# A change to a kernel

A Trainium2 kernel in raw Bass. Each change is traced through the code before it is run; then its result is given, and at the end why.

## The inputs

From the reference program:

~~~python
kernel_name = 'mk_hybrid_d1_jaxref_r8_20dd0f'
~~~

The reference program's inputs, by name, type and shape:

~~~text
L0_attn_a_x: float32 [16, 256, 128]
L0_attn_a_Wq: float32 [128, 128]
L0_attn_a_bq: float32 [128]
L0_attn_a_Wk: float32 [128, 128]
L0_attn_a_bk: float32 [128]
L0_attn_a_Wv: float32 [128, 128]
L0_attn_a_bv: float32 [128]
L0_attn_a_Wo: float32 [128, 128]
L0_attn_a_bo: float32 [128]
L0_attn_b_c_attn_w: float32 [128, 384]
L0_attn_b_c_attn_b: float32 [384]
L0_attn_b_c_proj_w: float32 [128, 128]
L0_attn_b_c_proj_b: float32 [128]
L0_ffn_gate_w: float32 [64, 128]
L0_ffn_gate_bias: float32 [64]
L0_ffn_Wg: float32 [64, 88, 128]
L0_ffn_Wu: float32 [64, 88, 128]
L0_ffn_Wd: float32 [64, 128, 88]
L0_ffn_Sg: float32 [176, 128]
L0_ffn_Su: float32 [176, 128]
L0_ffn_Sd: float32 [128, 176]
~~~

## The kernel

This version passes the check below. Parts that the changes do not touch are left out, as marked.

~~~python
from contextlib import ExitStack
import numpy as np
import concourse.bass as bass
from concourse import mybir
F32 = mybir.dt.float32
F32R = mybir.dt.float32r
F16 = mybir.dt.float16
BF16 = mybir.dt.bfloat16
I32 = mybir.dt.int32
ACT = mybir.ActivationFunctionType
ALU = mybir.AluOpType
AX = mybir.AxisListType
P = 128
D = 128
BATCH, SEQ = 16, 256
TOKENS = BATCH * SEQ
TILE = 512
NTILES = TOKENS // TILE
# ... lines 19 to 21 left out
EXPERTS, INNER = 64, 88
GROUPS, GSIZE, TOP_GROUPS = 8, 8, 4
ROUTED = EXPERTS * INNER
SHARED = 2 * INNER
SHARED_UNITS = 2
# ... lines 27 to 31 left out
PAIRS = NSUBS // 2
U32 = mybir.dt.uint32
RUN = 4
TAIL = 2 * P
HALF = P // 2
SLOTS = 5
LOCAL = 304
LOCAL_PAD = 320
TILE_RUNS = 32
MTILES = 368
MGROUPS = MTILES // 4
DUMP = MTILES * TILE_RUNS
# ... lines 44 to 47 left out
UNITS = SHARED_UNITS * NTILES
EARLY = 8
UNIT = 8
XS, WS, HS, TS = 64.0, 16.0, 16.0, 64.0
GUW = 4 * INNER
YS = 16.0
ROUND = 12582912.0
FAR = 1024
# ... lines 56 to 106 left out
def layernorm(nc, g, tag, logits, ins=None, masks=False):
    with ExitStack() as ctx:
        def sb(n, s, d=F32): return ctx.enter_context(nc.sbuf_tensor(f"{tag}_{n}", s, d))
# ... lines 110 to 115 left out
        centred, squared, var_ready, log_ready, rstd_ready, normed, hi_ready, lo_ready = (
# ... lines 117 to 206 left out
        def _(dve):
            if first:
                dve.wait_ge(flow_hi, 1)
                dve.scalar_tensor_tensor(w16[:, 1, :], g.wqkv_a[:], WS, w16[:, 0, :], ALU.mult, ALU.subtract).then_inc(flow_lo, 1)
            for n in range(NTILES + 1):
# ... lines 212 to 221 left out
                if n < NTILES:
                    dve.wait_ge(rstd_ready, n + 1)
                    dve.wait_ge(centred, n + 1)
                    if n >= 3:
                        dve.wait_ge(hi_ready, n - 2)
                        dve.wait_ge(lo_ready, n - 2)
                    dve.tensor_tensor(xn[:, n % 3, :], centre[n % C], rstd[:, n % 2, :], ALU.mult).then_inc(normed, 1)
                if n >= 1:
# ... lines 230 to 233 left out
                    dve.scalar_tensor_tensor(g.xl[:, at], xn[:, m % 3, :], XS, g.xh[:, at], ALU.mult, ALU.subtract).then_inc(lo_ready, 1)
            if first:
                dve.wait_ge(bias_sum, 1)
                dve.tensor_tensor(g.bo_sum[:], g.bank[5][:, 0:1], g.bo_b[:], ALU.add).then_inc(weights_lo, 1)
        @block.gpsimd
        def _(pool):
            steps = [0]
            def then(ins):
                steps[0] += 1
                ins.then_inc(made, 1)
                pool.wait_ge(made, steps[0])
            for m in range(NTILES):
# ... lines 246 to 252 left out
                pool.tensor_scalar(g.xh[:, m * TILE:(m + 1) * TILE], xn[:, m % 3, :], XS, None, ALU.mult).then_inc(hi_ready, 1)
def routing(nc, g, tag):
    with ExitStack() as ctx:
        def sb(n, s, d=F32): return ctx.enter_context(nc.sbuf_tensor(f"{tag}_{n}", s, d))
# ... lines 257 to 270 left out
        need = sb("need", [P, GROUPS])
        top8 = sb("top8", [P, NSUBS, 8])
# ... lines 273 to 289 stand in the diff
        def _(act):
            for k in range(4):
                act.activation(scores[:, k * 512:(k + 1) * 512], g.bank[4 + k], ACT.Sigmoid,
                               scale=1.0 / (XS * WS)).then_inc(scored, 1)
            def turned_rows(k):
                act.wait_ge(turned, k + 1)
                act.activation(g.xw[:, 4 * k:4 * k + 4, :].rearrange("p b c -> p (b c)"), g.bank[k % 2].bitcast(F16),
                               ACT.Copy).then_inc(copied, 1)
# ... lines 298 to 313 stand in the diff
                for k in range(PAIRS // 2):
                    q = half * PAIRS // 2 + k
                    act.activation(g.place[:, q, :], ps_rank[:, k, :], ACT.Identity, bias=start4[:, q:q + 1]).then_inc(place_ready, 1)
            for u in range(UNITS):
# ... lines 318 to 345 stand in the diff
            def link(ins):
                steps[0] += 1
                ins.then_inc(chain, 1)
                dve.wait_ge(chain, steps[0])
# ... lines 350 to 356 stand in the diff
            c3 = choice[:].rearrange("p (s e) -> p s e", e=EXPERTS)
# ... lines 358 to 383 left out
            link(dve.tensor_tensor(beat4, by4[:, :, 1, :].unsqueeze(2).to_broadcast(shape),
# ... lines 385 to 391 stand in the diff
            link(dve.tensor_tensor(beat2, by2[:, :, 1, :].unsqueeze(2).to_broadcast(shape),
                                   by2[:, :, 0, :].unsqueeze(3).to_broadcast(shape), ALU.is_gt))
            for k in range(2):
                link(dve.tensor_tensor(a2[:, :, 0, :], a2[:, :, 0, :], beat2[:, :, :, k], ALU.add))
                link(dve.tensor_tensor(a2[:, :, 1, :], a2[:, :, 1, :], beat2[:, :, k, :], ALU.subtract))
# ... lines 397 to 399 left out
            link(dve.tensor_tensor(a1[:, :, 0], a1[:, :, 0], beat1, ALU.add))
# ... lines 401 to 406 stand in the diff
                link(dve.tensor_tensor(by_group[:, groups, :], by_group[:, groups, :],
                                       chosen[:, groups].unsqueeze(2).to_broadcast([P, n, GSIZE]), ALU.mult))
                blocks = range(half * PAIRS, (half + 1) * PAIRS)
# ... lines 410 to 423 stand in the diff
            dve.tensor_scalar(g.runs[:], g.runs[:], ROUND, None, ALU.subtract).then_inc(runs_ready, 1)
# ... lines 425 to 441 stand in the diff
                if k >= 2:
                    pe.wait_ge(copied, k - 1)
                out = g.bank[k % 2].bitcast(F16)
# ... lines 445 to 449 left out
            def gate(u):
                v, c = divmod(u, SHARED_UNITS)
                x = slice(v * TILE, (v + 1) * TILE)
                if u < 2:
                    pe.wait_ge(scored, 2 * u + 2)
                for ps, a, free in ((ps_gate[u % 2], 0, silu_done), (ps_up[u % 2], 2 * INNER, up_copied)):
                    if u >= 2:
                        pe.wait_ge(free, u - 1)
                    w_hi, w_lo = g.sgu[:, c, a:a + INNER], g.sgu[:, c, a + INNER:a + 2 * INNER]
                    pe.matmul(ps[0:INNER, :], w_hi, g.xh[:, x], start=True, stop=False)
                    pe.matmul(ps[0:INNER, :], w_hi, g.xl[:, x], start=False, stop=False)
                    m = pe.matmul(ps[0:INNER, :], w_lo, g.xh[:, x], start=False, stop=True)
# ... lines 462 to 475 stand in the diff
                    q = half * PAIRS // 2 + k
                    m = pe.matmul(ps_count[:, q:q + 1], picked[:, q * P:(q + 1) * P], g.ones16[:, 0:1], start=True, stop=True)
                return m
            def rank(half):
# ... lines 480 to 486 stand in the diff
                m.then_inc(ranked, 1)
# ... lines 488 to 507 stand in the diff
        sem = g.sems(tag)
        N = NSUBS * EXPERTS
        scores, picked, runs, before, ends = g.scores, g.picked, g.runs, g.before, g.ends
# ... lines 511 to 516 stand in the diff
        both, first, used = (summed[:, k, :] for k in range(3))
# ... lines 518 to 529 left out
        latest = sb("latest", [P, CHUNKS, TILE_RUNS])
# ... lines 531 to 542 stand in the diff
        hi, lo = (halves[:, h, :, :].rearrange("p q m -> p (q m)") for h in range(2))
        ps_z = [g.bank[0][:, 0:LOCAL], g.bank[5][:, 0:LOCAL]]
        ps_rows = [g.psum[:, 512:1536], g.psum[:, 1536:2560]]
        small = g.bank[6]
# ... lines 547 to 550 left out
        ps_found = g.bank[7][:, 0:PAIRS * 8].rearrange("p (q h c two) -> p q h c two", h=2, c=2, two=2)
        ps_table = g.bank[7][:, P:P + CHUNKS * 2 * NSUBS]
        ps_origin = g.bank[7][:, 384:384 + CHUNKS * TILE_RUNS]
        ps_wT = g.bank[7].bitcast(F16)
        K = SLOTS * PAIRS
        SMALL_PRODUCT, TILE0_PRODUCT, PASSED_PRODUCT, TABLE_PRODUCT, FOUND_PRODUCT, ORIGIN_PRODUCT = range(1, 7)
        block = ctx.enter_context(nc.Block())
        @block.sync
# ... lines 559 to 565 stand in the diff
                else:
                    for h in range(2):
                        at = (2 * q + h) * LOCAL_PAD + TAIL
                        sp.dma_start(g.x_table[at:at + HALF, :], sent[h * HALF:(h + 1) * HALF, c, :]).then_inc(written[c], 16)
            for c in range(4):
                sp.wait_ge(written[c], 16 * PAIRS)
            sp.wait_ge(written[4], 32 * PAIRS)
        @block.tensor
# ... lines 574 to 593 stand in the diff
                            m = pe.matmul(ps_rows[k % 2][:, at], pick[:, b % 4, j, c * P:(c + 1) * P], g.xw[:, b, :],
                                          start=True, stop=True)
                        else:
                            for h in range(2):
                                a = b - 1 + h
                                m = pe.matmul(ps_rows[k % 2][h * HALF:(h + 1) * HALF, at], pick[:, a % 4, j, TAIL:LOCAL_PAD],
                                              g.xw[:, a, :], start=True, stop=True)
                    m.then_inc(rows_ready, 1)
            def weights_turned(r):
                h, u = divmod(r, 2)
                if h == 0:
                    pe.wait_ge(hi_ready, 1)
                else:
                    pe.wait_ge(lo_ready, 1)
                if r == 0:
                    pe.wait_ge(origin_ready, 1)
                    pe.wait_ge(looked, 1)
                else:
                    pe.wait_ge(wT_copied, r)
                for k in range(8):
                    m = pe.transpose(ps_wT[:, k * P:(k + 1) * P], halves[:, h, 8 * u + k, :], g.ident16[:])
                m.then_inc(wT_ready, 1)
            def aside(b):
                if b == 1:
                    pe.wait_ge(tiles_ready, 1)
                    pe.matmul(ps_tile0, g.earlier[:], tiles[:], start=True, stop=True).then_inc(product_ready, 1)
                elif b == 4:
                    pe.wait_ge(passed_ready, 1)
                    pe.matmul(ps_passed, g.ones16[0:EXPERTS, 0:1], passed[:], start=True, stop=True).then_inc(product_ready, 1)
                elif b == 8:
# ... lines 624 to 629 left out
                    m.then_inc(product_ready, 1)
                elif b == 12:
                    pe.wait_ge(parts_ready, 1)
                    pe.wait_ge(table_copied, 1)
                    pe.wait_ge(owner_ready, PAIRS - EARLY)
                    for q in range(PAIRS):
                        for c in range(2):
                            pe.matmul(ps_found[:, q, :, c, :], g.owner[:, q, c * P:(c + 1) * P], parts[:, q, :, :], start=True, stop=True)
                    for q in range(PAIRS):
                        for h in range(2):
                            half = slice(h * EXPERTS, (h + 1) * EXPERTS)
                            m = pe.matmul(ps_tail[half, q, :], g.owner[half, q, TAIL:LOCAL_PAD], parts[half, q, h, :], start=True, stop=True)
                    m.then_inc(product_ready, 1)
                elif b == 22:
# ... lines 644 to 647 left out
                                          latest[:, k, :], g.ident[:].rearrange("p (s i) -> p i s", i=4)[:, i, :], start=True, stop=True)
# ... lines 649 to 663 stand in the diff
            def weights_taken(r):
                h, u = divmod(r, 2)
                act.wait_ge(wT_ready, r + 1)
                if r == 0:
                    act.wait_ge(lo_ready, 1)
# ... lines 669 to 674 stand in the diff
                act.activation(sent[:, c, :], ps_rows[k % 2], ACT.Copy).then_inc(sent_act, 1)
                if k == 40:
                    act.wait_ge(weighed, 1)
                    act.activation(hi, scores[:], ACT.Copy).then_inc(hi_ready, 1)
# ... lines 679 to 682 left out
        def _(pool):
            pool.iota(spot_i[:], pattern=[[TILE_RUNS * P, CHUNKS], [1, TILE_RUNS]], base=0, channel_multiplier=TILE_RUNS).then_inc(spot_ready, 1)
            pool.tensor_tensor(scores[:], picked[:], scores[:], ALU.mult).then_inc(masked, 1)
# ... lines 686 to 691 stand in the diff
            for k in range(CHUNKS):
                pool.wait_ge(compared, k + 1)
                pool.tensor_tensor(seen[:], seen[:], table[:, k, 1, :].unsqueeze(1).to_broadcast(shape), ALU.mult).then_inc(seen_ready, 1)
            pool.wait_ge(hi_ready, 1)
            pool.tensor_tensor(lo, scores[:], hi, ALU.subtract).then_inc(lo_ready, 1)
        @block.vector
        def _(dve):
            steps = [0]
            def link(ins):
                steps[0] += 1
                ins.then_inc(chain, 1)
                dve.wait_ge(chain, steps[0])
# ... lines 704 to 719 stand in the diff
                    link(dve.tensor_copy(summed[:], ps_summed))
# ... lines 721 to 723 left out
                    dve.tensor_scalar(tiles[:], tiles[:], ROUND, None, ALU.subtract).then_inc(tiles_ready, 1)
                elif b == 1:
                    link(dve.tensor_tensor(base[:], upto[:], both, ALU.subtract))
                    link(dve.tensor_tensor(base[:], first, base[:], ALU.add))
                    link(dve.tensor_tensor(over[:], g.local_run[:, 4:5].to_broadcast([P, PAIRS]), used, ALU.is_ge))
                    link(dve.tensor_scalar(over[:], over[:], 65536.0, g.local_run[:, 4:5], ALU.mult, ALU.add))
                elif b == 2:
                    dve.wait_ge(tiles_ready, 1)
                    dve.wait_ge(product_ready, TILE0_PRODUCT)
                    dve.tensor_copy(tile0[:], ps_tile0)
                    link(dve.tensor_tensor(tile1[:], ps_tile0, tiles[:], ALU.add))
                    dve.tensor_scalar(passed[:], g.ramp[0:EXPERTS, :], tile1[0:EXPERTS, 0:1], None, ALU.is_ge).then_inc(passed_ready, 1)
# ... lines 736 to 754 left out
                elif b == 6:
                    dve.wait_ge(product_ready, PASSED_PRODUCT)
# ... lines 757 to 771 left out
                elif b == 9:
                    dve.wait_ge(product_ready, TABLE_PRODUCT)
                    dve.tensor_copy(table[:].rearrange("p k w b -> p (k w b)"), ps_table).then_inc(table_copied, 1)
                elif b == 13:
                    dve.wait_ge(product_ready, FOUND_PRODUCT)
# ... lines 777 to 782 left out
                    dve.tensor_tensor(g.row[:, :, 4], tail[:], g.spare_run[:], ALU.min).then_inc(looked, 1)
# ... lines 784 to 787 left out
                if b in (14, 15, 17):
                    k = {14: 0, 15: 1, 17: 2}[b]
                    if k == 0:
                        dve.wait_ge(table_copied, 1)
                        dve.wait_ge(spot_ready, 2)
                    else:
                        dve.wait_ge(latest_made, k)
                    dve.tensor_tensor(seen[:], spot[:, k, :].unsqueeze(2).to_broadcast(seen_shape),
                                      table[:, k, 0, :].unsqueeze(1).to_broadcast(seen_shape), ALU.is_ge).then_inc(compared, 1)
                if b == 20:
                    dve.wait_ge(latest_made, CHUNKS)
                    dve.wait_ge(spot_ready, 2)
                    link(dve.tensor_tensor(latest[:], latest[:], spot[:], ALU.add))
                    dve.tensor_scalar(latest[:], latest[:], SHIFT, 0.0, ALU.subtract, ALU.max).then_inc(latest_ready, 1)
                elif b == 23:
                    dve.wait_ge(product_ready, ORIGIN_PRODUCT)
                    dve.tensor_scalar(g.origin[:], ps_origin, float(SENT_ROWS - 1), None, ALU.min).then_inc(origin_ready, 1)
            for j in range(RUN):
                i = dve.memset(nth4[:, j:j + 1], float(j))
# ... lines 807 to 813 left out
            link(dve.memset(ofs[:, MTILES:], 0.0))
# ... lines 815 to 822 stand in the diff
        def sb(n, s, d=F32): return ctx.enter_context(nc.sbuf_tensor(f"{tag}_{n}", s, d))
        sem = g.sems(tag)
        xg = [sb(f"xg{k}", [P, RUN * 2 * D], F16) for k in range(4)]
        xT = [sb(f"xT{k}", [P, 2, P, RUN], F16) for k in range(3)]
        h = [sb(f"h{k}", [INNER, TILE]) for k in range(3)]
        hh = [sb(f"hh{k}", [INNER, TILE], F16) for k in range(3)]
        hl = [sb(f"hl{k}", [INNER, TILE], F16) for k in range(3)]
        y = [sb(f"y{k}", [P, 4, 2, D], F16) for k in range(4)]
        ps_T, ps_gate, ps_up, ps_out = ([g.bank[2 * k], g.bank[2 * k + 1]] for k in range(4))
        (turned, xT_ready, gate_done, up_done, silu_done, h_ready, hh_ready, hl_ready, down_done, y_ready) = (
            sem(n) for n in ("turned", "xT_ready", "gate_done", "up_done", "silu_done", "h_ready", "hh_ready",
                             "hl_ready", "down_done", "y_ready"))
# ... lines 835 to 840 left out
        def _(sp):
            for s in range(G):
                sp.wait_ge(y_ready, s + 1)
                rows = g.y_table[s * P:(s + 1) * P, :].rearrange("(i r) (j d) -> (r j) i d", r=TILE_RUNS, d=2 * D)
                sp.dma_start(rows, y[s % 4][:].rearrange("p i h d -> p i (h d)")).then_inc(stored[s % 4], 16)
# ... lines 846 to 978 left out
def combine(nc, g, tag, out_dram):
    with ExitStack() as ctx:
        def sb(n, s, d=F32): return ctx.enter_context(nc.sbuf_tensor(f"{tag}_{n}", s, d))
        sem = g.sems(tag)
        rows = sb("rows", [P, 3, 2, RUN, 2, D], F16)
# ... lines 984 to 990 left out
        tail_made, block_made, tail_copied, block_copied, tail_back, block_back, tail_summed, summed, added, stored, unit_made = (
# ... lines 992 to 1012 left out
        def _(pe):
            def tables(out, n, b, at, half):
                own = g.owner[half, b // 2, at]
# ... lines 1016 to 1109 left out
        if out_dram is not None:
            @block.sync
            def _(sp):
                for n in range(NTILES):
                    at = slice(n * TILE, (n + 1) * TILE)
                    sp.wait_ge(added, NSUB * (n + 1))
                    sp.dma_start(out_dram[:, at], g.x_res[:, at]).then_inc(stored, 16)
                sp.wait_ge(stored, 16 * NTILES)
def flow_attention(nc, g, ins, tag):
    with ExitStack() as ctx:
        def sb(n, s, d=F32): return ctx.enter_context(nc.sbuf_tensor(f"{tag}_{n}", s, d))
# ... lines 1121 to 1139 left out
        ps_v, ps_cs = g.bank[2], g.bank[7][:, 0:4 * HEADS]
        ps_kv = [g.psum[:, 1536:2560], g.psum[:, 2560:3584]]
        ps_oT = ps_proj = g.bank[7]
        (qkv_ready, qk_ready, qke_ready, v_copied, cum_ready, dots_ready, flow_ready, fcum_ready, cons_ready, cs_ready,
         alloc_ready, alloc_scaled, ccum_ready, comp_ready, vs_ready, qs_ready, kv_ready, kvcum_ready, mixed, o_ready, oT_ready, oT_copied,
         proj_ready, added, chain, made) = (sem(n) for n in (
             "qkv_ready", "qk_ready", "qke_ready", "v_copied", "cum_ready", "dots_ready", "flow_ready", "fcum_ready",
             "cons_ready", "cs_ready", "alloc_ready", "alloc_scaled", "ccum_ready", "comp_ready", "vs_ready", "qs_ready", "kv_ready",
             "kvcum_ready", "mixed", "o_ready", "oT_ready", "oT_copied", "proj_ready", "added", "chain", "made"))
        N = NTILES
        PER = EXPERTS // NTILES
        COLS = PER * INNER
# ... lines 1152 to 1158 stand in the diff
        block = ctx.enter_context(nc.Block())
        def by_expert(ap):
            return ap.rearrange("p (e c) -> p e c", c=INNER)
        def cols(s):
            t, b = s // 2, s % 2
            return slice(b * SEQ + t * P, b * SEQ + (t + 1) * P)
        @block.sync
# ... lines 1166 to 1172 stand in the diff
                sp.dma_start(w_stage[0][:], ins["wg"][:, i * COLS:(i + 1) * COLS]).then_inc(w_loaded, 16)
                sp.dma_start(w_stage[1][:], ins["wu"][:, i * COLS:(i + 1) * COLS]).then_inc(w_loaded, 16)
                sp.dma_start(d_stage[:], ins["wd"][i * COLS:(i + 1) * COLS, :].rearrange("(e p) d -> p e d", p=INNER)).then_inc(w_loaded, 16)
            sp.wait_ge(cleared, 1)
            for k in range(PAIRS):
                rows = slice(DUMP + k * P, DUMP + (k + 1) * P)
                sp.dma_start(g.y_table[rows, :], zero[:]).then_inc(zeroed, 16)
            sp.wait_ge(zeroed, 16 * PAIRS)
        @block.tensor
        def _(pe):
# ... lines 1183 to 1216 left out
            for i in range(N + 2):
                j, done = i - 1, i - 2
                if done >= 0:
                    pe.wait_ge(o_ready, 4 * done + 4)
                    pe.wait_ge(comp_ready, min(i, N))
                    if done >= 1:
                        pe.wait_ge(added, done)
# ... lines 1224 to 1241 left out
                if i < N:
                    pe.wait_ge(cs_ready, i + 1)
                    if done >= 0:
                        pe.wait_ge(added, done + 1)
# ... lines 1246 to 1251 left out
        def _(act):
            def take(i):
# ... lines 1254 to 1256 left out
                act.activation(qk[:, i % 2, :, :].rearrange("p s d -> p (s d)"), ps_qk, ACT.Sigmoid, scale=1.0 / (XS * WS)).then_inc(qk_ready, 1)
                act.activation(v[:, i % 2, :, :].rearrange("p s d -> p (s d)"), ps_v, ACT.Copy, scale=1.0 / (XS * WS)).then_inc(v_copied, 1)
                act.wait_ge(qk_ready, i + 1)
                for a, b in ((0, D), (D, 0)):
                    m = act.activation(qke[:, :, a:a + D], qk[:, i % 2, :, b:b + D], ACT.Identity, bias=eps[:, 0:1])
# ... lines 1262 to 1273 stand in the diff
                    act.wait_ge(oT_ready, done + 1)
                    if done >= 1:
                        act.wait_ge(proj_ready, done)
                    act.activation(oT[:], ps_oT, ACT.Copy).then_inc(oT_copied, 1)
                if i < N:
# ... lines 1279 to 1291 left out
                    act.activation(d_stage[:], d_stage[:], ACT.Copy, scale=WS).then_inc(w_scaled, 1)
# ... lines 1293 to 1295 left out
                    act.activation(g.wd[0][:, i * PER:(i + 1) * PER, :], d_stage[:], ACT.Copy).then_inc(w_hi, 1)
        @block.vector
        def _(dve):
            steps = [0]
            def link(ins):
                steps[0] += 1
                ins.then_inc(chain, 1)
                dve.wait_ge(chain, steps[0])
# ... lines 1304 to 1323 left out
            for i in range(N + 2):
# ... lines 1325 to 1346 left out
                if done >= 0:
                    dve.wait_ge(proj_ready, done + 1)
                    x = g.x_res[:, done * TILE:(done + 1) * TILE]
                    dve.scalar_tensor_tensor(x, ps_proj, g.bo_a[:, 0:1], x, ALU.add, ALU.add).then_inc(added, 1)
# ... lines 1351 to 1377 left out
        def _(pool):
# ... lines 1379 to 1387 left out
            for i in range(N):
# ... lines 1389 to 1406 left out
                if i == 0:
                    pool.wait_ge(s_hi, 1)
                    for k in range(2):
# ... lines 1410 to 1416 stand in the diff
                                       g.gu[2 * k][:, i * PER:(i + 1) * PER, :], ALU.subtract).then_inc(w_lo, 1)
                pool.tensor_tensor(g.wd[1][:, i * PER:(i + 1) * PER, :], d_stage[:],
                                   g.wd[0][:, i * PER:(i + 1) * PER, :], ALU.subtract).then_inc(w_lo, 1)
KEYS = 64.0
AREA = 3 * P
def softmax_attention(nc, g, tag):
    with ExitStack() as ctx:
        def sb(n, s, d=F32): return ctx.enter_context(nc.sbuf_tensor(f"{tag}_{n}", s, d))
        sem = g.sems(tag)
        q_st, k_st = sb("q_st", [P, 4, QUADS, SEQ], F16), sb("k_st", [P, 4, QUADS, SEQ], F16)
        plain = sb("plain", [P, 2, TILE])
# ... lines 1428 to 1448 left out
        B = BATCH
        UNITS = 4 * B
        SLOTS = UNITS + 8 + 2 + 8
# ... lines 1452 to 1561 left out
        def _(pe):
# ... lines 1563 to 1604 left out
            for k in range(SLOTS):
                for half in range(2):
# ... lines 1607 to 1623 left out
                    for t in range(2):
                        if first:
                            for n in range(2):
                                i = 2 * half + n
                                rows = slice(32 * i, 32 * i + 24)
                                m = pe.matmul(out[:, n, 2 * t * P:(2 * t + 1) * P], q_st[rows, b % 4, h, span(t)],
                                              k_st[rows, b % 4, h, span(t)], start=False, stop=(t == 1))
                        if second:
                            for n in range(2):
                                i = 2 * (1 - half) + n
                                rows = slice(32 * i, 32 * i + 25)
                                m2 = pe.matmul(out2[:, n, t * SEQ:SEQ + t * P], k_st[rows, b2 % 4, h2, span(t)],
                                               q_st[rows, b2 % 4, h2, t * P:SEQ], start=True, stop=True)
                    if first:
                        for n in range(2):
                            i = 2 * half + n
                            rows = slice(32 * i, 32 * i + 24)
# ... lines 1641 to 1663 left out
        def _(act):
            act.wait_ge(cleared, 5)
            def work(job):
                kind, n = job[0], job[1]
                if kind == "raw":
# ... lines 1669 to 1671 left out
                    act.activation(plain[:, job[2], :], ps_x, ACT.Identity, bias=g.bqk[:, job[2]:job[2] + 1],
                                   scale=1.0 / (XS * WS)).then_inc(qk_plain, 1)
                elif kind == "value":
# ... lines 1675 to 1677 left out
                    act.activation(vv[:, n % 2, :, :, 0:HD], ps_x.rearrange("p (s h d) -> p s h d", s=4, d=HD), ACT.Copy,
                                   scale=1.0 / (XS * WS)).then_inc(v_ready, 1)
# ... lines 1680 to 1706 left out
        def _(dve):
# ... lines 1708 to 1736 left out
            for k in range(SLOTS):
                for half in range(2):
                    if k < UNITS:
# ... lines 1740 to 1748 left out
                        if h == 3 and half == 1:
# ... lines 1750 to 1753 left out
                            rows = maxrows[:, b % 2, :, :, :].rearrange("p t h (i r) -> p t (h i) r", r=32)
# ... lines 1755 to 1758 left out
def setup(nc, g, ins, tag, first):
    with ExitStack() as ctx:
# ... lines 1761 to 1768 left out
        def _(sp):
# ... lines 1770 to 1777 left out
            for row in (0, 32):
                sp.dma_start(g.bias[row:row + 1, :], ins["bqkv_a"]).then_inc(bias_loaded, 16)
# ... lines 1780 to 1783 left out
        def _(pool):
            k = [0]
            def then(ins):
                k[0] += 1
                ins.then_inc(made, 1)
# ... lines 1789 to 1806 left out
        def _(dve):
# ... lines 1808 to 1810 left out
            dve.scalar_tensor_tensor(g.gate16[:, 1, :], g.gate_wT[:], WS, g.gate16[:, 0, :], ALU.mult, ALU.subtract).then_inc(gate_lo, 1)
        @block.scalar
        def _(act):
            act.wait_ge(loaded, 16 * loads[0])
            act.activation(g.gate16[:, 0, :], g.gate_wT[:], ACT.Copy, scale=WS).then_inc(gate_hi, 1)
def build(nc, ins, outT):
    with ExitStack() as ctx:
# ... lines 1818 to 1826 left out
        def sb(n, s, d=F32): return ctx.enter_context(nc.sbuf_tensor(n, s, d))
        g.psum = ctx.enter_context(nc.psum_tensor("psum", [P, 8 * 512], F32))
        g.bank = [g.psum[:, k * 512:(k + 1) * 512] for k in range(8)]
# ... lines 1830 to 1837 left out
        g.ramp, g.minus4 = sb("ramp", [P, MTILES], F16), sb("minus4", [P, LOCAL_PAD], F16)
# ... lines 1839 to 1845 stand in the diff
        def constants(c2, tag):
# ... lines 1847 to 1927 left out
def kernel(**inputs):
# ... lines 1929 to 1931 left out
    arrays, ins = {}, {}
    for name, a in lay_out(inputs).items():
        arrays[f"in_{name}_dram"] = a
        ins[name] = nc.dram_tensor(f"in_{name}_dram", a.shape, mybir.dt.from_np(a.dtype), kind="ExternalInput").ap()
# ... lines 1936 to 1939 left out
~~~

## The check

Each version is built for the chip and then run in the instruction-level simulator with its race detector on. The run must end, and the outputs must be finite and agree with the reference within bounds. A version can fail by a data race, a semaphore race, a deadlock, NaN or inf, wrong values, a read of memory that it has not written, or a refusal by the build. The simulator fills memory that was never written with NaN and refuses most reads of bytes that still belong to an earlier tile.

## Change 1, to the kernel above

~~~diff
--- before.py
+++ after.py
@@ -273,17 +273,15 @@
         start4 = sb("start4", [P, PAIRS])
         silu = [sb(f"silu{k}", [INNER, TILE]) for k in range(3)]
         up = [sb(f"up{k}", [INNER, TILE]) for k in range(3)]
-        hh = [sb(f"hh{k}", [INNER, TILE], F16) for k in range(2)]
-        hl = [u[:].bitcast(F16)[:, 0:TILE] for u in up]
         (scored, chain, turned, copied, picked_ready, ranked, counted, runs_ready, before_ready, start_ready, place_ready,
-         gate_up, silu_done, up_copied, h_ready, hh_ready, hl_ready, down_done, added) = (
+         gate_up, silu_done, up_copied, h_ready, down_done, added) = (
              sem(n) for n in ("scored", "chain", "turned", "copied", "picked_ready", "ranked", "counted", "runs_ready",
                               "before_ready", "start_ready", "place_ready", "gate_up", "silu_done", "up_copied", "h_ready",
-                              "hh_ready", "hl_ready", "down_done", "added"))
+                              "down_done", "added"))
         by_group = choice[:].rearrange("p (n e) -> p n e", e=GSIZE)
         ps_rank = g.psum[:, 0:1024].rearrange("p (q t) -> p q t", t=P)
-        ps_count, ps_before = g.bank[2][:, 0:PAIRS], g.bank[2][:, PAIRS:2 * PAIRS]
-        ps_down = g.bank[3]
+        ps_count, ps_before = g.bank[0][:, 0:PAIRS], g.bank[1][:, 0:PAIRS]
+        ps_down = g.bank[2:4]
         ps_gate, ps_up = (g.bank[4], g.bank[6]), (g.bank[5], g.bank[7])
         block = ctx.enter_context(nc.Block())
         @block.scalar
@@ -298,16 +296,11 @@
             def taken(u):
                 act.wait_ge(gate_up, u + 1)
                 if u >= 3:
-                    act.wait_ge(hl_ready, u - 2)
+                    act.wait_ge(down_done, u - 2)
                 act.activation(silu[u % 3][:], ps_gate[u % 2][0:INNER, :], ACT.Silu, scale=1.0 / (XS * WS)).then_inc(silu_done, 1)
                 if u >= 3:
-                    act.wait_ge(down_done, u - 2)
-                act.activation(up[u % 3][:], ps_up[u % 2][0:INNER, :], ACT.Copy, scale=HS / (XS * WS)).then_inc(up_copied, 1)
-            def rounded(u):
-                act.wait_ge(h_ready, u + 1)
-                if u >= 2:
-                    act.wait_ge(down_done, u - 1)
-                act.activation(hh[u % 2][:], silu[u % 3][:], ACT.Copy).then_inc(hh_ready, 1)
+                    act.wait_ge(h_ready, u - 2)
+                act.activation(up[u % 3][:], ps_up[u % 2][0:INNER, :], ACT.Copy, scale=1.0 / (XS * WS)).then_inc(up_copied, 1)
             def placed(half):
                 act.wait_ge(ranked, half + 1)
                 act.wait_ge(start_ready, 1)
@@ -318,28 +311,14 @@
                 if u < 8:
                     turned_rows(u)
                 taken(u)
-                if u >= 1:
-                    rounded(u - 1)
-                if u == 11:
-                    placed(0)
-                if u == 13:
-                    placed(1)
-            rounded(UNITS - 1)
+            placed(0)
+            placed(1)
         @block.gpsimd
         def _(pool):
-            def gated(u):
+            for u in range(UNITS):
                 pool.wait_ge(silu_done, u + 1)
                 pool.wait_ge(up_copied, u + 1)
                 pool.tensor_tensor(silu[u % 3][:], silu[u % 3][:], up[u % 3][:], ALU.mult).then_inc(h_ready, 1)
-            def low(u):
-                pool.wait_ge(h_ready, u + 1)
-                pool.wait_ge(hh_ready, u + 1)
-                pool.tensor_tensor(hl[u % 3], silu[u % 3][:], hh[u % 2][:], ALU.subtract).then_inc(hl_ready, 1)
-            for u in range(UNITS):
-                gated(u)
-                if u >= 1:
-                    low(u - 1)
-            low(UNITS - 1)
         @block.vector
         def _(dve):
             steps = [0]
@@ -350,7 +329,7 @@
             def add(v):
                 dve.wait_ge(down_done, SHARED_UNITS * (v + 1))
                 x = g.x_res[:, v * TILE:(v + 1) * TILE]
-                dve.scalar_tensor_tensor(x, ps_down, 1.0 / (WS * HS), x, ALU.mult, ALU.add).then_inc(added, 1)
+                dve.tensor_tensor(x, ps_down[v % 2], x, ALU.add).then_inc(added, 1)
             for k in range(GROUPS):
                 i = dve.memset(need[:, k:k + 1], TOP_GROUPS - 0.5 - (4 * (k // 4) + 2 * (k // 2 % 2) + k % 2))
             link(i)
@@ -385,7 +364,6 @@
                                    by4[:, :, 0, :].unsqueeze(3).to_broadcast(shape), ALU.is_gt))
             link(dve.tensor_reduce(a4[:, :, 0, :], beat4, AX.X, ALU.add))
             link(dve.tensor_reduce(a4[:, :, 1, :], beat4.rearrange("p s a b -> p s b a"), AX.X, ALU.add, negate=True))
-            add(0)
             by2 = gscore[:].rearrange("p (n h k) -> p n h k", h=2, k=2)
             a2 = ahead[:].rearrange("p (n h k) -> p n h k", h=2, k=2)
             shape = [P, NSUBS * 2, 2, 2]
@@ -401,6 +379,7 @@
             link(dve.tensor_tensor(a1[:, :, 1], a1[:, :, 1], beat1, ALU.subtract))
             link(dve.tensor_tensor(chosen[:].rearrange("p (s k) -> p s k", k=GROUPS), ahead[:].rearrange("p (s k) -> p s k", k=GROUPS),
                                    need[:].unsqueeze(1).to_broadcast([P, NSUBS, GROUPS]), ALU.is_lt))
+            add(0)
             n = NG // 2
             for half, cols in enumerate((FIRST, SECOND)):
                 groups = slice(half * n, (half + 1) * n)
@@ -410,14 +389,13 @@
                 for k in blocks:
                     i = dve.max(top8[:, k, :], choice[:, k * EXPERTS:(k + 1) * EXPERTS])
                 link(i)
-                add(2 * half + 1)
                 for k in blocks:
                     e = slice(k * EXPERTS, (k + 1) * EXPERTS)
                     i = dve.match_replace(work[:, e], top8[:, k, :], choice[:, e], NEG)
                 link(i)
                 dve.tensor_scalar(picked[:, cols], work[:, cols], NEG / 2, None, ALU.is_lt).then_inc(picked_ready, 1)
-                if half == 0:
-                    add(2)
+                add(half + 1)
+            add(3)
             dve.wait_ge(counted, 1)
             link(dve.tensor_scalar(g.runs[:], ps_count, 1.0 / RUN, 0.5 - 0.5 / RUN, ALU.mult, ALU.add))
             link(dve.tensor_scalar(g.runs[:], g.runs[:], ROUND, None, ALU.add))
@@ -425,17 +403,16 @@
             add(4)
             dve.wait_ge(runs_ready, 1)
             dve.wait_ge(before_ready, 1)
-            dve.tensor_scalar(start4[:], ps_before, float(RUN), -float(FAR), ALU.mult, ALU.add).then_inc(start_ready, 1)
+            dve.tensor_scalar(start4[:], ps_before, float(RUN), -float(FAR), ALU.mult, ALU.add)
             dve.tensor_copy(g.before[:], ps_before)
-            link(dve.tensor_tensor(g.ends[:], ps_before, g.runs[:], ALU.add))
+            dve.tensor_tensor(g.ends[:], ps_before, g.runs[:], ALU.add).then_inc(start_ready, 1)
+            dve.wait_ge(start_ready, 1)
             for q in range(EARLY):
                 own = g.owner[:, q, :]
                 link(dve.tensor_scalar(own, g.ramp[:, 0:LOCAL_PAD], g.before[:, q:q + 1], None, ALU.is_ge))
                 dve.scalar_tensor_tensor(own, g.ramp[:, 0:LOCAL_PAD], g.ends[:, q:q + 1], own, ALU.is_lt, ALU.mult)
-                if q == 3:
-                    add(5)
-            add(6)
-            add(7)
+                if q in (1, 3, 5):
+                    add(5 + q // 2)
         @block.tensor
         def _(pe):
             def turn(k):
@@ -462,14 +439,11 @@
                 m.then_inc(gate_up, 1)
             def down(u):
                 c = u % SHARED_UNITS
-                pe.wait_ge(hl_ready, u + 1)
-                pe.wait_ge(hh_ready, u + 1)
-                if c == 0 and u >= 2:
-                    pe.wait_ge(added, u // SHARED_UNITS)
-                w_hi, w_lo = g.sd[:, c, 0:D], g.sd[:, c, D:2 * D]
-                pe.matmul(ps_down, w_hi, hh[u % 2][:], start=(c == 0), stop=False)
-                pe.matmul(ps_down, w_hi, hl[u % 3], start=False, stop=False)
-                pe.matmul(ps_down, w_lo, hh[u % 2][:], start=False, stop=(c == SHARED_UNITS - 1)).then_inc(down_done, 1)
+                pe.wait_ge(h_ready, u + 1)
+                v = u // SHARED_UNITS
+                if c == 0 and v >= 2:
+                    pe.wait_ge(added, v - 1)
+                pe.matmul(ps_down[v % 2], g.sd[:, c, :], silu[u % 3][:], start=(c == 0), stop=(c == SHARED_UNITS - 1)).then_inc(down_done, 1)
             def count(half):
                 pe.wait_ge(picked_ready, half + 1)
                 for k in range(PAIRS // 2):
@@ -480,7 +454,7 @@
                 if half:
                     pe.wait_ge(place_ready, PAIRS // 2)
                 else:
-                    pe.wait_ge(copied, 8)
+                    pe.wait_ge(start_ready, 1)
                 for k in range(PAIRS // 2):
                     q = half * PAIRS // 2 + k
                     m = pe.matmul(ps_rank[:, k, :], picked[:, q * P:(q + 1) * P], g.tri16[:], start=True, stop=True)
@@ -488,20 +462,21 @@
             for u in range(UNITS):
                 if u < 8:
                     turn(u)
-                if u == 10:
+                if u == 12:
+                    pe.wait_ge(copied, 8)
                     count(0)
-                    rank(0)
+                if u == 14:
                     count(1).then_inc(counted, 1)
-                if u == 11:
+                if u == 15:
                     pe.wait_ge(runs_ready, 1)
                     pe.matmul(ps_before, g.earlier[:], g.runs[:], start=True, stop=True).then_inc(before_ready, 1)
-                if u == 14:
-                    rank(1)
                 gate(u)
                 if u >= 2:
                     down(u - 2)
+            rank(0)
             down(UNITS - 2)
             down(UNITS - 1)
+            rank(1)
 def dispatch(nc, g, tag):
     with ExitStack() as ctx:
         def sb(n, s, d=F32): return ctx.enter_context(nc.sbuf_tensor(f"{tag}_{n}", s, d))
@@ -511,6 +486,7 @@
         pick = sb("pick", [P, 4, RUN, LOCAL_PAD], F16)
         sent = sb("sent", [P, SLOTS, RUN * 2 * D], F16)
         nth4 = sb("nth4", [P, RUN])
+        until = [sb(f"until{k}", [P, LOCAL_PAD], F16) for k in range(2)]
         halves = sb("halves", [P, 2, PAIRS, P], F16)
         upto, base, delta, block64 = (sb(n, [P, PAIRS]) for n in ("upto", "base", "delta", "block64"))
         summed = sb("summed", [P, 3, PAIRS])
@@ -531,12 +507,12 @@
         (offsets_ready, pick_ready, rows_ready, sent_act, padded, chain, tiles_ready,
          owner_ready, parts_ready, passed_ready, table_parts, table_copied, seen_ready,
          latest_made, latest_ready, origin_ready, masked, total_ready, weighed, hi_ready, lo_ready, wT_ready, wT_copied,
-         spot_ready, looked, compared, product_ready) = (
+         spot_ready, looked, compared, product_ready, sent_dve, bounds_ready) = (
              sem(n) for n in ("offsets_ready", "pick_ready", "rows_ready", "sent_act", "padded", "chain",
                               "tiles_ready", "owner_ready", "parts_ready", "passed_ready",
                               "table_parts", "table_copied", "seen_ready",
                               "latest_made", "latest_ready", "origin_ready", "masked", "total_ready", "weighed", "hi_ready",
-                              "lo_ready", "wT_ready", "wT_copied", "spot_ready", "looked", "compared", "product_ready"))
+                              "lo_ready", "wT_ready", "wT_copied", "spot_ready", "looked", "compared", "product_ready", "sent_dve", "bounds_ready"))
         written = [sem(f"written{k}") for k in range(SLOTS)]
         seen_shape = [P, TILE_RUNS, NSUBS]
         w3 = scores[:].rearrange("p (s e) -> p s e", e=EXPERTS)
@@ -559,7 +535,10 @@
         def _(sp):
             for k in range(K):
                 q, c = divmod(k, SLOTS)
-                sp.wait_ge(sent_act, k + 1)
+                if c == 4 and q % 2:
+                    sp.wait_ge(sent_dve, q // 2 + 1)
+                else:
+                    sp.wait_ge(sent_act, k + 1 - q // 2)
                 if c < 4:
                     at = (2 * q + c // 2) * LOCAL_PAD + c % 2 * P
                     sp.dma_start(g.x_table[at:at + P, :], sent[:, c, :]).then_inc(written[c], 16)
@@ -574,20 +553,23 @@
         def _(pe):
             def offsets(b):
                 half = slice((b % 2) * EXPERTS, (b % 2 + 1) * EXPERTS)
-                if b >= 2:
-                    pe.wait_ge(pick_ready, b - 1)
                 if b >= 2 * EARLY:
                     pe.wait_ge(owner_ready, b // 2 - EARLY + 1)
                 pe.matmul(ps_z[b % 2], g.place[half, b // 2, :], g.owner[half, b // 2, 0:LOCAL], start=True, stop=False)
                 pe.matmul(ps_z[b % 2], g.ones16[half, :], g.minus4[half, 0:LOCAL], start=False, stop=True).then_inc(offsets_ready, 1)
+            def copied(k):
+                q, c = divmod(k, SLOTS)
+                if c == 4 and q % 2:
+                    pe.wait_ge(sent_dve, q // 2 + 1)
+                else:
+                    pe.wait_ge(sent_act, k + 1 - q // 2)
             def rows(b):
-                pe.wait_ge(pick_ready, b + 1)
                 if b == 0:
                     pe.wait_ge(padded, 1)
                 for c in range(2 + b % 2):
                     k = SLOTS * (b // 2) + 2 * (b % 2) + c
                     if k >= 2:
-                        pe.wait_ge(sent_act, k - 1)
+                        copied(k - 2)
                     for j in range(RUN):
                         at = slice(j * 2 * D, (j + 1) * 2 * D)
                         if c < 2:
@@ -649,15 +631,16 @@
                     m.then_inc(product_ready, 1)
                 elif b in (25, 27, 29, 31):
                     weights_turned((b - 25) // 2)
+            offsets(0)
+            offsets(1)
             pe.matmul(ps_both, g.same_expert[:], runs[:], start=True, stop=True)
             pe.matmul(ps_first, g.first_half[:], runs[:], start=True, stop=True)
             pe.matmul(ps_used, g.same_half[:], runs[:], start=True, stop=True).then_inc(product_ready, 1)
-            offsets(0)
-            offsets(1)
             for b in range(NSUBS):
-                rows(b)
+                pe.wait_ge(pick_ready, b + 1)
                 if b + 2 < NSUBS:
                     offsets(b + 2)
+                rows(b)
                 aside(b)
         @block.scalar
         def _(act):
@@ -669,6 +652,8 @@
                 act.activation((g.w_hi, g.w_lo)[h][:, 8 * u:8 * u + 8, :].rearrange("p q t -> p (q t)"), ps_wT, ACT.Copy).then_inc(wT_copied, 1)
             for k in range(K):
                 q, c = divmod(k, SLOTS)
+                if c == 4 and q % 2:
+                    continue
                 act.wait_ge(rows_ready, k + 1)
                 if q >= 1:
                     act.wait_ge(written[c], (16 if c < 4 else 32) * q)
@@ -686,6 +671,15 @@
             pool.wait_ge(spot_ready, 1)
             pool.tensor_copy(spot[:], spot_i[:]).then_inc(spot_ready, 1)
             pool.wait_ge(spot_ready, 2)
+            for q in range(EARLY, PAIRS):
+                k = q - EARLY
+                at = g.owner[:, q, :]
+                pool.tensor_scalar(at, g.ramp[:, 0:LOCAL_PAD], before[:, q:q + 1], None, ALU.is_ge)
+                pool.tensor_scalar(until[k % 2][:], g.ramp[:, 0:LOCAL_PAD], ends[:, q:q + 1], None, ALU.is_lt).then_inc(bounds_ready, 1)
+                pool.wait_ge(bounds_ready, k + 1)
+                pool.tensor_tensor(at, at, until[k % 2][:], ALU.mult).then_inc(owner_ready, 1)
+                if k >= 1:
+                    pool.wait_ge(owner_ready, k)
             pool.wait_ge(total_ready, 1)
             pool.tensor_tensor(w3, w3, total[:].unsqueeze(2).to_broadcast([P, NSUBS, EXPERTS]), ALU.mult).then_inc(weighed, 1)
             shape = [P, TILE_RUNS, NSUBS]
@@ -704,16 +698,18 @@
             def rounded(out):
                 link(dve.tensor_scalar(out, out, ROUND, None, ALU.add))
                 link(dve.tensor_scalar(out, out, ROUND, None, ALU.subtract))
-            def own(q):
-                at = g.owner[:, q, :]
-                link(dve.tensor_scalar(at, g.ramp[:, 0:LOCAL_PAD], before[:, q:q + 1], None, ALU.is_ge))
-                dve.scalar_tensor_tensor(at, g.ramp[:, 0:LOCAL_PAD], ends[:, q:q + 1], at, ALU.is_lt, ALU.mult).then_inc(owner_ready, 1)
             def choose(b):
                 dve.wait_ge(offsets_ready, b + 1)
                 if b >= 4:
                     dve.wait_ge(rows_ready, SLOTS * (b // 2 - 1))
                 dve.tensor_tensor(pick[:, b % 4, :, 0:LOCAL], ps_z[b % 2].unsqueeze(1).to_broadcast([P, RUN, LOCAL]),
                                   nth4[:].unsqueeze(2).to_broadcast([P, RUN, LOCAL]), ALU.is_equal).then_inc(pick_ready, 1)
+            def tail_sent(q):
+                k = SLOTS * q + 4
+                dve.wait_ge(rows_ready, k + 1)
+                if q >= 1:
+                    dve.wait_ge(written[4], 32 * q)
+                dve.tensor_copy(sent[:, 4, :], ps_rows[k % 2]).then_inc(sent_dve, 1)
             def aside(b):
                 if b == 0:
                     dve.wait_ge(product_ready, SMALL_PRODUCT)
@@ -815,8 +811,8 @@
             for b in range(NSUBS):
                 if b + 2 < NSUBS:
                     choose(b + 2)
-                if b < PAIRS - EARLY:
-                    own(EARLY + b)
+                if b % 4 == 3:
+                    tail_sent(b // 2)
                 aside(b)
 def experts(nc, g, tag):
     with ExitStack() as ctx:
@@ -1152,7 +1148,6 @@
         w_stage = [sb("wg_stage", [P, COLS]), sb("wu_stage", [P, COLS])]
         d_stage = sb("wd_stage", [INNER, PER, D])
         s_stage = sb("s_stage", [P, 2, SHARED])
-        sd_stage = sb("sd_stage", [INNER, SHARED_UNITS, D])
         zero = sb("zero", [P, RUN * 2 * D], F16)
         w_loaded, w_scaled, w_hi, w_lo, s_loaded, s_scaled, s_hi, zeroed, cleared = (
             sem(n) for n in ("w_loaded", "w_scaled", "w_hi", "w_lo", "s_loaded", "s_scaled", "s_hi", "zeroed", "cleared"))
@@ -1166,7 +1161,7 @@
         def _(sp):
             sp.dma_start(s_stage[:, 0, :], ins["wg"][:, ROUTED:]).then_inc(s_loaded, 16)
             sp.dma_start(s_stage[:, 1, :], ins["wu"][:, ROUTED:]).then_inc(s_loaded, 16)
-            sp.dma_start(sd_stage[:], ins["wd"][ROUTED:, :].rearrange("(e p) d -> p e d", p=INNER)).then_inc(s_loaded, 16)
+            sp.dma_start(g.sd[:], ins["wd"][ROUTED:, :].rearrange("(e p) d -> p e d", p=INNER)).then_inc(s_loaded, 16)
             for i in range(N):
                 if i >= 1:
                     sp.wait_ge(w_lo, 3 * i)
@@ -1262,12 +1257,11 @@
                 m.then_inc(qke_ready, 1)
             take(0)
             act.wait_ge(s_loaded, 48)
-            act.activation(s_stage[:], s_stage[:], ACT.Copy, scale=WS)
-            act.activation(sd_stage[:], sd_stage[:], ACT.Copy, scale=WS).then_inc(s_scaled, 1)
+            act.activation(s_stage[:], s_stage[:], ACT.Copy, scale=WS).then_inc(s_scaled, 1)
             act.wait_ge(s_scaled, 1)
             for k in range(2):
-                act.activation(g.sgu[:, :, 2 * k * INNER:(2 * k + 1) * INNER], by_expert(s_stage[:, k, :]), ACT.Copy)
-            act.activation(g.sd[:, :, 0:D], sd_stage[:], ACT.Copy).then_inc(s_hi, 1)
+                m = act.activation(g.sgu[:, :, 2 * k * INNER:(2 * k + 1) * INNER], by_expert(s_stage[:, k, :]), ACT.Copy)
+            m.then_inc(s_hi, 1)
             for i in range(N + 2):
                 done = i - 2
                 if done >= 0:
@@ -1410,7 +1404,6 @@
                         a = 2 * k * INNER
                         pool.tensor_tensor(g.sgu[:, :, a + INNER:a + 2 * INNER], by_expert(s_stage[:, k, :]),
                                            g.sgu[:, :, a:a + INNER], ALU.subtract)
-                    pool.tensor_tensor(g.sd[:, :, D:2 * D], sd_stage[:], g.sd[:, :, 0:D], ALU.subtract)
                 pool.wait_ge(w_hi, i + 1)
                 for k in range(2):
                     pool.tensor_tensor(g.gu[2 * k + 1][:, i * PER:(i + 1) * PER, :], by_expert(w_stage[k][:]),
@@ -1839,7 +1832,7 @@
         g.local_run, g.spare_run = sb("local_run", [P, SLOTS]), sb("spare_run", [P, PAIRS])
         g.gu = [sb(f"gu{k}", [P, EXPERTS, INNER], F16) for k in range(4)]
         g.wd = [sb(f"wd{k}", [INNER, EXPERTS, D], F16) for k in range(2)]
-        g.sgu, g.sd = sb("sgu", [P, SHARED_UNITS, GUW], F16), sb("sd", [INNER, SHARED_UNITS, 2 * D], F16)
+        g.sgu, g.sd = sb("sgu", [P, SHARED_UNITS, GUW], F16), sb("sd", [INNER, SHARED_UNITS, D])
         g.x_table = nc.dram_tensor("x_table", [SENT_ROWS, RUN * 2 * D], F16, kind="Internal").ap()
         g.y_table = nc.dram_tensor("y_table", [RUN_ROWS, RUN * 2 * D], F16, kind="Internal").ap()
         g.qk_dram = nc.dram_tensor("qk_scratch", [2, 2, QUADS, P, TILE], F16, kind="Internal").ap()
~~~

### Trace

**Step 1. Hunks in order.**
- Routing allocation: hh and hl go, with hh_ready and hl_ready. ps_count moves to bank 0, ps_before to bank 1, and ps_down becomes banks 2 and 3.
- Routing ACT: taken(u) gets new waits, the up scale is 1/(XS*WS), rounded goes, and placed(0) and placed(1) move to the end.
- Routing pool: one multiply per unit.
- Routing DVE: add(v) becomes a plain add. The calls move. start_ready moves to the third instruction.
- Routing PE: down is one fp32 matmul. count, rank and ps_before move.
- Dispatch: `until` (2 × 640 B), sent_dve and bounds_ready are new. SP, PE and ACT split the tail copies. Pool builds owner[8..15]. DVE gains tail_sent and loses own. PE reorders offsets.
- flow_attention and build: sd is fp32 `[INNER, 2, D]`, loaded directly by DMA.

**Step 2. Scale and operands of down.** silu is silu(x), up is now unscaled, and sd is unscaled, so the product needs no factor, and `ps_down[v % 2], x, ALU.add` applies none. lhsT is `g.sd[:, c, :]` [88,128] fp32 and rhs is silu [88,512] fp32. Both sides are fp32, and 512 fp32 columns fill one bank. The DVE add has one PSUM input. g.sd keeps its size: 2*2*128*2 = 1024 B before, 2*128*4 = 1024 B now.

**Step 3. Who writes g.sd?** `sp.dma_start(g.sd[:], ins["wd"][ROUTED:, :]...)` increments s_loaded. The three loads make 48, and ACT waits `s_loaded, 48`. The reader sits in a later block. s_scaled reaches 1 from one activation. s_hi reaches 1 from `m` after both sgu writes. The pool still adds three to w_lo per i, which matches `3 * i`.

**Step 4. silu and up reuse.** For u=3, ACT overwrites silu[0] after down_done 1 (down(0) has read it) and up[0] after h_ready 1 (pool unit 0 has read it). For u=15 the values are 13 and 13, naming unit 12. Can this stall? down(12) is issued in PE trip 14, before gate(15), and needs h_ready 13, which comes from taken(12). There is no cycle.

**Step 5. ps_down banks and added.** Bank v%2 was last read by add(v-2), and `pe.wait_ge(added, v - 1)` names exactly it. By hand:
- down(4), trip 6, needs added 1. add(0) needs down_done 2.
- down(8), trip 10, needs added 3. add(2) follows picked_ready 2 and needs down(5).
- down(10), trip 12, needs add(3), which stands before `counted` and needs down(7).
- down(12), trip 14, needs add(4), which follows runs_ready and so needs count(1). count(1) is issued earlier in trip 14, and add(4)'s own down(9) belongs to trip 11.
- down(14), after the loop, needs add(5) at q=1, which needs down(11).

add(6) at q=3 needs down(13) and add(7) at q=5 needs down(15). rank(0) stands before down(14) and needs only start_ready, issued before the q loop. All of these advance.

**Step 6. Banks 0 and 1.** Are the transposed rows still being read when count writes? `pe.wait_ge(copied, 8)` at u=12 covers all eight copies. DVE reads ps_count before runs_ready. PE writes bank 1 after runs_ready, and DVE reads it in three instructions, the last of which increments start_ready. VectorE is a strict FIFO, so the last one's completion covers the first two. rank(0) overwrites both banks after start_ready. rank(1) waits place_ready 8, the end of placed(0). ACT's placed(0) waits ranked 1, already issued. The count matmuls are single start/stop groups, so bit clearing hurts no partial sum, and the two down groups lie in separate banks.

**Step 7. Tail counters.** ACT skips k=9, 19, ..., 79. After k=10 (q=2) it has made 10 copies, and the formula gives 11-1=10. After k=78 (q=15), 79-7=72; copies through 78 omit seven, so 72. sent_dve for q=15 is 8, and DVE calls tail_sent at b=3,7,...,31, giving q=1,3,...,15: eight calls.

**Step 8. tail_sent by hand.** b=3: k=9, wait rows_ready 10. PE rows(3) produces k=7,8,9 and needs pick_ready 4, given by choose(3) in DVE trip 1. PE k=9 reuses ps_rows[1] after copied(7). The written[4] wait is 32, both halves of q=0. ACT at q=2 waits 64, so slot 4 alternates safely. PE k=11 waits copied(9), sent_dve 1, issued in DVE trip 3, while PE trip 4 needs only choose(4) from trip 2.
Middle, b=19: rows(19) needs choose(19) from trip 17. ACT at k=40 waits for weighed, and the pool gets there after its owner loop and total_ready; the producer of total is left out.
Last, b=31: rows(31) follows PE aside(29), which waits wT_copied 2. ACT's weights_taken calls are in left-out lines 679-682. If one is tied to a skipped k such as 69, the new `continue` would lose it. The printed lines do not show this.

**Step 9. offsets order.** offsets(b+2) overwrites ps_z[b%2] after `pick_ready, b + 1`, which is the read of choose(b). The initial offsets(0) and offsets(1) need owner q=0 and place q=0, both built in routing. DVE choose(b+2) in trip b needs offsets in PE trip b, whose preceding aside(b-1) waits on DVE results from earlier trips where printed, such as tiles_ready from trip 0, passed_ready from trip 2, table_copied from trip 9, looked from trip 13 and origin_ready from trip 23. pick reuse is unchanged: choose(4) waits rows_ready 5, after rows(1) has read pick[0]. ps_z lies in banks 0 and 5, ps_rows in 1-4, so DVE's tail read of ps_rows[1] (banks 3 and 4) meets no PE write until copied(k).

**Step 10. Pool owner loop.** k=0: at is written, until[0] is written and counted, `bounds_ready, 1` is waited, then the product is made. The Trainium skill says Pool instructions need a completion wait when another core wrote the bytes. Here each core keeps its own partitions and the wait exists anyway, and completion of the second implies each core has finished the first. k=2 reuses until[0], and `owner_ready, 1` was waited at k=1. k=7: until[1] was released by owner_ready 6, waited at k=6. PE b=16 waits owner_ready 1, and b=12's aside waits 8. The loop waits on nothing external, so it cannot block. Operands are all SBUF; before and ends are [P,1] pointer scalars.

**Step 11. Space.** Dispatch grows by 1280 B; other blocks shrink. The total cannot be formed, since many allocations are left out, though the visible large buffers are heavy.

**Step 12. Weighing.** No printed line gives a fault. The riskiest new access is DVE's read of ps_rows in tail_sent against PE's next write. It closes with `copied(k - 2)` and `sent_dve, q // 2 + 1`. What stays open is the hidden placement of weights_taken beside `continue`, and SBUF room for `until`. The forecast is that the version should pass.

Verdict before the run: it passes the check (chance of passing: 79 in 100).

### Result

The version passed the check. It also gave the right result on a Trainium2 chip.

## Why change 1 passed

A near version deadlocked:

~~~text
DeadlockException: Deadlock detected!
simulate(): machine quiescent with 44 timeline(s) still parked — deadlock:
  core 0 I-2330: parked on SemWait { wait: SyncWait { sync_type: semaphore, id: 177, ant_name: Some("moe1_route_gate_up"), wait_mode: sem_ge_imm, wait_value: Some(14), wait_reg: None }, receive_overhead_ns: 4 }
  core 0 I-2406: parked on SemWait { wait: SyncWait { sync_type: semaphore, id: 178, ant_name: Some("moe1_route_silu_done"), wait_mode: sem_ge_imm, wait_value: Some(14), wait_reg: None }, receive_overhead_ns: 8 }
[cut]
~~~

From that version to this one:

~~~diff
--- before.py
+++ after.py
@@ -396,9 +396,10 @@
                 dve.tensor_scalar(picked[:, cols], work[:, cols], NEG / 2, None, ALU.is_lt).then_inc(picked_ready, 1)
                 add(half + 1)
+            add(3)
             dve.wait_ge(counted, 1)
             link(dve.tensor_scalar(g.runs[:], ps_count, 1.0 / RUN, 0.5 - 0.5 / RUN, ALU.mult, ALU.add))
             link(dve.tensor_scalar(g.runs[:], g.runs[:], ROUND, None, ALU.add))
             dve.tensor_scalar(g.runs[:], g.runs[:], ROUND, None, ALU.subtract).then_inc(runs_ready, 1)
-            add(3)
+            add(4)
             dve.wait_ge(runs_ready, 1)
             dve.wait_ge(before_ready, 1)
@@ -411,6 +412,6 @@
                 link(dve.tensor_scalar(own, g.ramp[:, 0:LOCAL_PAD], g.before[:, q:q + 1], None, ALU.is_ge))
                 dve.scalar_tensor_tensor(own, g.ramp[:, 0:LOCAL_PAD], g.ends[:, q:q + 1], own, ALU.is_lt, ALU.mult)
-                if q % 2:
-                    add(4 + q // 2)
+                if q in (1, 3, 5):
+                    add(5 + q // 2)
         @block.tensor
         def _(pe):
~~~

The schedule could most easily break in `pe.wait_ge(added, v - 1)`, because PE issues in order and DVE's `add` calls sit among waits on PE. `down(10)` runs in trip 12 with v = 5 and needs `added` at 4, which is `add(3)`. `count(1).then_inc(counted, 1)` comes only in trip 14. Here `add(3)` stands before `dve.wait_ge(counted, 1)` and needs only `down(7)`, from trip 9.

In the near version `add(3)` stood after the `counted` wait and the runs instructions. PE then waits in trip 12 for an `add` that DVE issues only after trip 14. `gate(12)` had raised `gate_up` to 13, so ACT parks on `gate_up` at 14 and a reader of `silu_done` parks at 14, as printed. The message does not show PE's and DVE's own waits, so the pair is likely, but the code gives the cycle directly.

A second cycle is removed as well. `down(12)` in trip 14 needs `add(4)`, which the near version issued at q = 1, after `before_ready` from trip 15. It now follows `runs_ready`'s producer and needs only `counted`, raised by `count(1)` earlier in trip 14, and `down(9)`, from trip 11. That cycle alone: not run. `if q in (1, 3, 5)` then gives `add` 5, 6 and 7.

The rule comes from the code: an increment must not stand behind a wait that the blocked queue has yet to satisfy.

The trace in hindsight. Step 5 decided it: its table of `down` against `add` gives trip 12 with `add(3)` before `counted`, and trip 14 with `add(4)` after `count(1)`. These recount correctly.

One statement is false. Step 8 says "PE trip 4 needs only choose(4) from trip 2"; that trip also waits for `sent_act`, for `sent_dve` 1 and, in `aside(4)`, for `passed_ready` 1 from DVE's `aside(2)`. All are available, so nothing changes.

Step 8's doubt about `weights_taken` beside `continue`, and step 11's about room for `until`, rested on left-out lines. The pass settles both. Step 12 named `tail_sent` as the riskiest place; the near run shows the `add` placement was one too.

To carry over. When accumulator drains are moved among waits on another in-order queue, list for each producer trip which drain it needs, and check that no wait before that drain is met only by a later trip of the same producer.
